# A change to a kernel

A Trainium2 kernel in Tile. Each change is traced through the code before it is run; then its result is given, and at the end why.

## The inputs

From the reference program:

~~~python
kernel_name = 'mk_seq_postln_d1_jaxref_r4_a90ee1'
~~~

The reference program's inputs, by name, type and shape:

~~~text
L0_attn_x: float32 [1, 4096, 512]
L0_attn_Wq: float32 [2048, 512]
L0_attn_Wk: float32 [512, 512]
L0_attn_Wv: float32 [512, 512]
L0_attn_Wo: float32 [512, 2048]
L0_ffn_SU_ug: float32 [512]
L0_ffn_SU_dp: float32 [2048]
L0_ffn_Wscale_ug: float32 [4096]
L0_ffn_Wscale_dp: float32 [512]
L0_ffn_W_up: float32 [2048, 512]
L0_ffn_W_gate: float32 [2048, 512]
L0_ffn_W_down: float32 [512, 2048]
~~~

## The kernel

This version passes the check below. Parts that the changes do not touch are left out, as marked.

~~~python
from contextlib import ExitStack
import numpy as np
import concourse.bass as bass
import concourse.tile as tile
from concourse import mybir
from concourse._compat import with_exitstack
F32 = mybir.dt.float32
F32R = mybir.dt.float32r
I32 = mybir.dt.int32
AF = mybir.ActivationFunctionType
ALU = mybir.AluOpType
AX = mybir.AxisListType
PSUM = bass.MemoryType.PSUM
DRAM = bass.MemoryType.DRAM
NTOK, DM, NH, KVH, HD, INTER = 4096, 512, 16, 4, 128, 2048
TB = 256
NB = NTOK // TB
EPS_DEN = 1e-6
EPS_LN = 1e-5
QA = 5
SA = 1
TAIL = 4
LAG = 1
def rsqrt_small(nc, pool, v, tag):
    n = v.shape[1]
    y = pool.tile([128, n], F32, tag=tag + "y", name=tag + "y")
    a = pool.tile([128, n], F32, tag=tag + "a", name=tag + "a")
    nc.scalar.activation(a, v, AF.Sqrt)
    nc.vector.reciprocal(y, a)
    nc.vector.tensor_tensor(a, y, y, ALU.mult)
    nc.vector.tensor_tensor(a, a, v, ALU.mult)
    nc.vector.tensor_scalar(a, a, -0.5, 1.5, ALU.mult, ALU.add)
    nc.vector.tensor_tensor(y, y, a, ALU.mult)
    return y
# ... lines 35 to 40 left out
):
    nc = tc.nc
    V, S, G, T = nc.vector, nc.scalar, nc.gpsimd, nc.tensor
    def dma(dst, src, pin=False):
        if dst.dtype == F32R:
            dst = dst.bitcast(F32)
        if src.dtype == F32R:
            src = src.bitcast(F32)
        i = nc.sync.dma_start(dst, src)
        if pin:
            tc.keep_in_program_order(i)
    cpool = ctx.enter_context(tc.tile_pool(name="cpool", bufs=1))
    wres = ctx.enter_context(tc.tile_pool(name="wres", bufs=28))
    praw = ctx.enter_context(tc.tile_pool(name="praw", bufs=3))
    pout = ctx.enter_context(tc.tile_pool(name="pout", bufs=3))
    dram = ctx.enter_context(tc.tile_pool(name="dram", bufs=1, space=DRAM))
    num_d = [dram.tile([128, KVH, 512], F32, name=f"num_d{t}") for t in range(32)]
    den_d = [dram.tile([KVH, 4, 2, 64], F32, name=f"den_d{t}") for t in range(32)]
    rec_d = [dram.tile([2048], F32, name=f"rec_d{t}") for t in range(32)]
    y_d = [dram.tile([128, DM], F32, name=f"y_d{t}") for t in range(32)]
    xs_d = [dram.tile([128, 2, 1024], F32, name=f"xs_d{b}") for b in range(NB)]
    yq_d = [[dram.tile([128, 2, 512], F32, name=f"yq_d{f}_{k}") for k in range(7)] for f in range(4)]
    was_d = [{k: dram.tile([128, 512], F32, name=f"was_d{p}{k}") for k in ("S1", "S2", "S3", "S4")} for p in range(8)]
    hop_d = [dram.tile([7, 2, 128, 8, 256], F32, name=f"hop_d{f}") for f in range(4)]
    wdop_d = [dram.tile([128, 8, 256], F32, name=f"wdop_d{k}") for k in range(7)]
    idt = cpool.tile([128, 128], F32, name="idt")
    rowm_s = cpool.tile([128, 1], F32, name="rowm_s")
    selr = cpool.tile([128, 4, 4], F32R, name="selr")
    sel32 = cpool.tile([128, 16], F32, name="sel32")
    def load_raw(src):
        raw = praw.tile([128, 512], F32, tag="raw", name="raw")
        dma(raw, src)
        return raw
    def hilo(hi, lo, src, eng=V):
        S.activation(hi, src, AF.Copy)
        eng.tensor_tensor(lo, src, hi.bitcast(F32), ALU.subtract)
    def load_w(src, pool=wres, eng=V, **kw):
        raw = load_raw(src)
        hi, lo = (pool.tile([128, 512], F32R, tag="w", name=n, **kw) for n in ("wh", "wl"))
        hilo(hi, lo, raw, eng)
        return hi, lo
    WO = []
    def load_wo(n):
        for _ in range(n):
            if len(WO) < NH - 2:
                WO.append(load_w(wo[len(WO)], eng=G if len(WO) % 2 else V))
    late = {}
    def recip(b):
        dn = pout.tile([128, 2, 16], F32, tag="dn", name="dn", bufs=2)
        for j in range(2):
            dma(dn[:, j], den_d[2 * b + j].rearrange("g h c q -> (g h c q)").rearrange("(p n) -> p n", p=128))
        V.reciprocal(dn, dn)
        for j in range(2):
            dma(rec_d[2 * b + j].rearrange("(p n) -> p n", p=128), dn[:, j])
    cur = {}
    def pre_rb(t, g, pin=False):
        rb = late["p"].tile([128, 512], F32, tag="rb", name="rb", bufs=5)
        dma(rb, rec_d[t][g * 512:(g + 1) * 512].partition_broadcast(128), pin)
        cur[t]["rb"].append(rb)
    def pre(t):
        if t in (12, 16):
            recip(NB - 2 + (t == 16))
        nt = late["p"].tile([128, 16, 128], F32, tag="nt", name="nt", bufs=2)
# ... lines 104 to 111 left out
        if t % 2 == 0:
            cur["yp"] = late["p"].tile([128, 2, DM], F32, tag="yp", name="yp", bufs=3)
        cur[t]["yp"] = cur["yp"]
        dma(cur["yp"][:, t % 2], x_n[t * 128:(t + 1) * 128])
    with ExitStack() as es:
        early = ExitStack()
        pe = early.enter_context(tc.tile_pool(name="ae", bufs=2, side="right"))
        p1 = es.enter_context(tc.tile_pool(name="a1", bufs=1))
        p2 = es.enter_context(tc.tile_pool(name="a2", bufs=2))
        p3 = es.enter_context(tc.tile_pool(name="a3", bufs=3))
        pmm = es.enter_context(tc.tile_pool(name="pmm", bufs=3, space=PSUM))
        psc = es.enter_context(tc.tile_pool(name="psc", bufs=1, space=PSUM))
        pnum = es.enter_context(tc.tile_pool(name="pnum", bufs=2, space=PSUM))
        pden = es.enter_context(tc.tile_pool(name="pden", bufs=1, space=PSUM))
        pst = es.enter_context(tc.tile_pool(name="pst", bufs=1, space=PSUM))
        ones4 = p1.tile([128, 4], F32, name="ones4")
        G.memset(ones4, 1.0)
        neg1 = p1.tile([128, 1], F32, name="neg1")
        G.memset(neg1, -1.0)
        W = {}
        blk = {}
        def weights_v(s, j):
            W["v", s, j] = load_w(wv[s, :, j * 512:(j + 1) * 512])
        def weights_k(s, g):
            W["k", s, g] = load_w(wk[2 * s + g])
        def weights_q(s, g):
            for h in range(4):
                W["q", s, g, h] = load_w(wq[8 * s + 4 * g + h])
        def load_x(n):
            b = n % NB
            hi = pe.tile([128, 4, 256], F32R, tag="xh", name="xh")
            lo = pe.tile([128, 4, 256], F32R, tag="xl", name="xl")
# ... lines 144 to 154 left out
            csb = pe.tile([128, 2, 256], F32, tag="csb", name="csb")
            dma(csb, cs[b])
            blk[n] = dict(xh=hi, xl=lo, csb=csb)
        def proj_v(n):
            s, b = divmod(n, NB)
            B = blk[n]
            ps = pmm.tile([128, 2, 256], F32, tag="mm", name="ps_v")
# ... lines 162 to 169 left out
            v32 = pe.tile([128, 2, 256], F32, tag="v32", name="v32")
            S.activation(v32, ps, AF.Copy)
            vhl = p1.tile([128, 2, 2, 256], F32R, tag="vhl", name="vhl")
# ... lines 173 to 175 left out
            vd = p2.tile([128, 2, 4, 256], F32R, tag="vd", name="vd")
# ... lines 177 to 180 left out
            vs = p1.tile([128, 2, 256], F32, tag="vs", name="vs")
# ... lines 182 to 188 left out
        def rope(ps, csb, f):
            cosb = csb[:, 0:1].to_broadcast([128, 2, 256])
            sinb = csb[:, 1:2].to_broadcast([128, 2, 256])
            sw = pe.tile([128, 2, 256], F32, tag="sw", name="sw", bufs=3)
# ... lines 193 to 197 left out
            x1 = pe.tile([128, 2, 256], F32, tag="x1", name="x1", bufs=3)
# ... lines 199 to 204 left out
        def proj(n, keys):
            B = blk[n]
            ps = pmm.tile([128, 2, 256], F32, tag="mm", name="ps_qk")
            for j, key in enumerate(keys):
                i = 0
                for k in range(4):
                    for wa, xa in ((0, "xh"), (0, "xl"), (1, "xh")):
                        T.matmul(ps[:, j], W[key][wa][:, k * 128:(k + 1) * 128], B[xa][:, k],
                                 start=i == 0, stop=i == 11)
                        i += 1
            return ps
        def proj_k(n):
            s, b = divmod(n, NB)
            B = blk[n]
            ps = proj(n, [("k", s, 0), ("k", s, 1)])
            kft = pe.tile([128, 2, 320], F32, tag="kft", name="kft")
# ... lines 221 to 225 left out
            khl = p2.tile([128, 2, 4, 2, 64], F32R, tag="khl", name="khl")
# ... lines 227 to 231 left out
            z = p2.tile([128, 2, 4], F32, tag="z", name="z")
            dz = p2.tile([128, 2, 4], F32, tag="dz", name="dz")
            for g in range(2):
                V.tensor_reduce(dz[:, g], kft[:, g, 1:257].rearrange("p (c j) -> p c j", c=4),
                                AX.X, ALU.add)
                V.tensor_tensor_scan(z[:, g], ones4, dz[:, g], blk[n - 1]["z"][:, g, 3:4] if b else 0.0,
                                     ALU.mult, ALU.add)
            V.tensor_copy(kh[:, :, :, 0], z)
            V.tensor_tensor(kl[:, :, :, 0], z, kh[:, :, :, 0].bitcast(F32), ALU.subtract)
            B.update(kft=kft, z=z, khl=khl)
        def nat_k(n):
            B = blk[n]
            kft = B["kft"]
            pt = pst.tile([128, 2, 2, 128], F32, tag="st", name="pt")
            for g in range(2):
                for j in range(2):
                    T.transpose(pt[:, g, j], kft[:, g, 1 + 128 * j:129 + 128 * j], idt)
            kfn = p1.tile([128, 2, 2, 128], F32, tag="kfn", name="kfn")
            S.activation(kfn, pt, AF.Copy)
            B["kfn"] = kfn
            B["S"] = []
        def state(n, g):
            s, b = divmod(n, NB)
            B = blk[n]
            ps = pst.tile([128, 4, 128], F32, tag="st", name="ps_s")
# ... lines 257 to 260 left out
            s32 = p3.tile([128, 4, 128], F32, tag="s32", name="s32")
            for i in (0, 2):
                if i:
                    prev = s32[:, 1:2]
                elif b:
                    prev = blk[n - 1]["S"][g][2][:, 3:4]
                else:
                    V.tensor_copy(s32[:, 0:2], ps[:, 0:2])
                    continue
                V.tensor_tensor(s32[:, i:i + 2], ps[:, i:i + 2], prev.to_broadcast([128, 2, 128]), ALU.add)
            sh = p3.tile([128, 4, 128], F32R, tag="sh", name="sh")
            sl = p3.tile([128, 4, 128], F32R, tag="sl", name="sl")
            B["S"].append((sh, sl, s32))
            yield
            S.activation(sh, s32, AF.Copy)
            yield
            V.tensor_tensor(sl, s32, sh.bitcast(F32), ALU.subtract)
        def proj_q(j):
            n, g, hp = j // 4, j // 2 % 2, j % 2
            s, b = divmod(n, NB)
            B = blk[n]
            ps = proj(n, [("q", s, g, 2 * hp), ("q", s, g, 2 * hp + 1)])
            f = yield from rope(ps, B["csb"], None)
            if hp == 0:
                B["q", g] = tuple(p3.tile([128, 4, 256], F32R, tag=t, name=t, bufs=4) for t in ("qh", "ql"))
            qh, ql = (a[:, 2 * hp:2 * hp + 2] for a in B["q", g])
            S.activation(qh, f, AF.Copy)
            yield
            V.tensor_tensor(ql, f, qh.bitcast(F32), ALU.subtract)
        def scores(j):
            n, g, p = slots[j]
            B = blk[n]
            qh, ql = B["q", g]
            pool, tag = (pmm, "mm") if j >= NQ - TAIL and j % 2 else (psc, "sc")
            ps = pool.tile([128, 2, 256], F32, tag=tag, name="ps_sc")
            for c2 in range(2):
# ... lines 297 to 302 left out
            am = p2.tile([64, 512], F32, tag="am", name="am")
            A = p3.tile([128, 2, 256], F32R, tag="A", name="A", bufs=4)
# ... lines 305 to 307 left out
            B["A", g, p] = A
            yield
            V.tensor_tensor(am, psf[0:64], Af[0:64].bitcast(F32), ALU.subtract)
            V.tensor_tensor(Af[64:128], psf[64:128], am, ALU.add)
# ... lines 312 to 315 left out
        def av(n, g, p):
            s, b = divmod(n, NB)
            B = blk[n]
            A = B.pop(("A", g, p))
            qh, ql = B["q", g]
            sh, sl, _ = B["S"][g]
            gs = slice(g * 128, (g + 1) * 128)
            if p == 0:
                B["den", g] = pden.tile([4, 256], F32, tag="den", name="ps_den")
            den = B["den", g]
            ps = pnum.tile([128, 2, 256], F32, tag="num", name="ps_num")
            for c2 in range(2):
                c = 2 * p + c2
                t = slice(64 * c, 64 * c + 64)
                ops = [(sh[:, c], qh[:, :, t]), (sh[:, c], ql[:, :, t]), (sl[:, c], qh[:, :, t]),
                       (B["vd"][:, 0, c, gs], A[:, c2]), (B["vd"][:, 1, c, gs], A[:, c2])]
                for i, (l, r) in enumerate(ops):
                    T.matmul(ps[:, c2], l, r, start=i == 0, stop=i == len(ops) - 1)
                T.matmul(den, selr[:, c], A[:, c2], start=c == 0, stop=c == 3)
            gg = 2 * s + g
            num = p3.tile([128, 4, 2, 64], F32, tag="num", name="num")
# ... lines 337 to 339 left out
            if p == 1:
                ds = pout.tile([4, 256], F32, tag="ds", name="ds", bufs=2)
# ... lines 342 to 345 left out
        def wcomb(p):
            r = {}
            for it in range(2):
                for kh in range(2):
                    x = wres.tile([128, 2, 2, 128], F32, tag="w", name="wq")
                    dma(x, wug[2 * p + it].rearrange("p (u k m) -> p u k m", u=2, k=4)[:, :, 2 * kh:2 * kh + 2])
                    r[it, kh] = x
            for key, o, a, b, op in (("S3", (0, 0), (0, 0), (1, 0), ALU.subtract), ("S1", (1, 0), (1, 0), (1, 1), ALU.add),
                                     ("S2", (1, 1), (0, 0), (1, 1), ALU.subtract), ("S4", (0, 1), (0, 1), (1, 1), ALU.add)):
                G.tensor_tensor(r[o], r[a], r[b], op)
                dma(was_d[p][key], r[o].rearrange("p u k m -> p (u k m)"))
        N = 2 * NB
        slots = [(n, g, p) for n in range(N) for g in range(2) for p in range(2)]
        NQ = len(slots)
# ... lines 360 to 370 left out
        def go(gen):
            if gen is not None:
                next(gen, None)
        def run(gen):
            for _ in gen:
                pass
# ... lines 377 to 393 left out
        for i, (n, g, p) in enumerate(slots):
            nxt = n + 1 < N
            sl = (g, p)
            r = i - 4 * (NB - 1)
            if r == -6:
# ... lines 399 to 407 left out
            if i == NQ - 3:
                early.close()
                late["s"] = ExitStack()
                late["p"] = late["s"].enter_context(tc.tile_pool(name="cl", bufs=2, side="right", reuse_waits="tile"))
                pre(0)
            go(gq)
            if sl == (0, 1):
                go(gk)
            if sl == (1, 0):
                go(gk)
            gq2 = proj_q(i + QA) if i + QA < NQ else None
            go(gq2)
            if sl == (0, 0):
                gk = proj_k(n + 1) if nxt else None
                go(gk)
                go(gs1)
                gs2 = state(n, 1)
                go(gs2)
            elif sl == (0, 1):
                gv = proj_v(n + 1) if nxt else None
                go(gv)
                go(gk)
                if n + 2 < N:
                    run(load_x(n + 2))
            elif sl == (1, 0):
                if nxt:
                    nat_k(n + 1)
            else:
                gs1 = state(n + 1, 0) if nxt else None
                go(gs1)
            go(gq)
            gsc = []
            while nsc < NQ and nsc <= i + SA + (i >= NQ - TAIL) + (i > NQ - TAIL):
                gsc.append(scores(nsc))
                go(gsc[-1])
                nsc += 1
            go(gq)
            if sl == (0, 0):
                go(gs2)
            elif sl == (0, 1):
                go(gv)
            elif sl == (1, 1):
                go(gs1)
            av(n, g, p)
            if sl == (0, 0):
                go(gs2)
            for x in gsc:
                go(x)
            gq = gq2
            if sl == (1, 0) and 3 <= n < 11:
                wcomb(n - 3)
            if sl == (1, 1):
                if NB + LAG <= n < N - 2 + LAG:
                    recip(n - NB - LAG)
                blk.pop(n - 1, None)
        pre(1)
    mid = ctx.enter_context(tc.tile_pool(name="mid", bufs=1, reuse_waits="tile"))
    sut = mid.tile([128, 4], F32, name="sut")
    wsc = mid.tile([128, 2, 16], F32, name="wsc")
    had32 = mid.tile([128, 128], F32, name="had32")
    hadr = mid.tile([128, 128], F32R, name="hadr")
    sudp = mid.tile([128, 16], F32, name="sudp")
    wsdp = mid.tile([128, DM], F32, name="wsdp")
    yop = ctx.enter_context(tc.tile_pool(name="yop", bufs=16, reuse_waits="tile"))
    def ytile(shape, dt, name):
        return yop.tile(list(shape), dt, tag="yo", name=name)
    def xtile(shape, dt, name):
        return mid.tile(list(shape), dt, tag="x4", name=name, bufs=2)
    def layer_norm(pool, xs, tag):
        n = len(xs)
        bs = pool.tile([128, n, 6], F32, tag="bs", name="bs")
        mv = pool.tile([128, n, 2], F32, tag="mv", name="mv")
        vv = pool.tile([128, n], F32, tag="vv", name="vv")
        nb = pool.tile([128, n], F32, tag="nb", name="nb")
        for j, x in enumerate(xs):
            V.bn_stats(bs[:, j], x)
            V.bn_aggr(mv[:, j], bs[:, j])
        V.tensor_scalar(vv, mv[:, :, 1], EPS_LN, None, ALU.add)
        rs = rsqrt_small(nc, pool, vv, tag)
        V.scalar_tensor_tensor(nb, mv[:, :, 0], -1.0, rs, ALU.mult, ALU.mult)
        for j, x in enumerate(xs):
            S.activation(x, x, AF.Identity, bias=nb[:, j:j + 1], scale=rs[:, j:j + 1])
    SEQ = ("a", "c", "a", "b", "a", "a", "b")
    WKEY = ("A11", "A12", "S2", "S1", "S3", "A22", "S4")
    YKEY = ("B11", "B21", "T2", "T1", "T3", "T4", "B22")
    def front(i, y2, spool, ptr, phd, alloc):
        f, c = divmod(i, 4)
        d = alloc[1]([128, 2, 4, 128], F32, "fd")
        for e in range(2):
            ps = ptr([128, 4, 128], "ps_tr")
            for k in range(4):
                T.transpose(ps[:, k], y2[e][:, k * 128:(k + 1) * 128], idt)
            for k in range(4):
                S.activation(ps[:, k], ps[:, k], AF.Copy, scale=sut[:, k:k + 1])
            hl = alloc[0]([128, 2, 4, 128], F32R, "fhl")
            hilo(hl[:, 0], hl[:, 1], ps)
            yield
            ps = phd([128, 4, 128], "ps_hd")
            T.matmul(ps, hadr, hl[:, 0], start=True, stop=False)
            T.matmul(ps, hadr, hl[:, 1], start=False, stop=True)
            pa = ps.rearrange("p (a b) m -> p a b m", b=2)
            odd = spool.tile([128, 2, 128], F32, tag="odd", name="odd", bufs=1)
            S.activation(odd, pa[:, :, 1], AF.Copy)
            da = d[:, e].rearrange("p (a b) m -> p a b m", b=2)
            V.tensor_tensor(da[:, :, 0], pa[:, :, 0], odd, ALU.add)
            V.tensor_tensor(da[:, :, 1], pa[:, :, 0], odd, ALU.subtract)
            yield
        q = alloc[0]([128, 2, 2, 2, 128], F32, "fq")
        G.tensor_tensor(q[:, 0], d[:, :, 0:2], d[:, :, 2:4], ALU.add)
        G.tensor_tensor(q[:, 1], d[:, :, 0:2], d[:, :, 2:4], ALU.subtract)
        def put(key, x):
            dma(yq_d[f][YKEY.index(key)][:, :, c * 128:(c + 1) * 128], x)
        put("B11", q[:, 0, 0])
        put("B21", q[:, 1, 0])
        put("B22", q[:, 1, 1])
        put("T3", d[:, 1, 2:4])
        yield
        tt = alloc[1]([128, 3, 2, 128], F32, "ft")
        G.tensor_tensor(tt[:, 0], q[:, 0, 1], q[:, 0, 0], ALU.subtract)
        G.tensor_tensor(tt[:, 1], tt[:, 0], q[:, 1, 1], ALU.subtract)
        G.tensor_tensor(tt[:, 2], tt[:, 1], q[:, 1, 0], ALU.add)
        put("T1", tt[:, 0])
        put("T2", tt[:, 1])
        put("T4", tt[:, 2])
    def yload(f, s):
        raw = (xtile if f else ytile)([128, 2, 512], F32, "yraw")
        dma(raw, yq_d[f][s])
        return raw
    def ysplit(s, raw):
        hi, lo = (ytile([128, 2, 512], F32R, n) for n in ("yoh", "yol"))
        if YKEY[s] == "T3":
            S.activation(hi, raw, AF.Copy, scale=-2.0)
            V.scalar_tensor_tensor(lo, raw, -2.0, hi.bitcast(F32), ALU.mult, ALU.subtract)
        else:
            hilo(hi, lo, raw)
        return hi, lo
    def step(g, n=1):
        for _ in range(n):
            if g is not None:
                next(g, None)
    YOPS = {}
    RAW, AOP = {}, {}
    def aload(n, s, x):
        p, key = n % 8, WKEY[s]
        if key[0] == "A":
            it, kh = 2 * p + (key[1] == "2"), key[2] == "2"
            dma(x, wug[it].rearrange("p (u k m) -> p u k m", u=2, k=4)[:, :, 2 * kh:2 * kh + 2])
        else:
            dma(x, was_d[p][key].rearrange("p (u k m) -> p u k m", u=2, k=2))
        RAW[n, s] = x
    def asplit(n, s):
        hi, lo = (wres.tile([128, 2, 2, 128], F32R, tag="w", name=x) for x in ("woh", "wol"))
        hilo(hi, lo, RAW.pop((n, s)))
        AOP[n, s] = (hi, lo)
    with ExitStack() as es:
        p2 = es.enter_context(tc.tile_pool(name="c2", bufs=2, reuse_waits="tile"))
        pwo = es.enter_context(tc.tile_pool(name="pwo", bufs=3, space=PSUM, reuse_waits="tile"))
        pfd = es.enter_context(tc.tile_pool(name="pfd", bufs=1, space=PSUM, reuse_waits="tile"))
        pon = es.enter_context(tc.tile_pool(name="pon", bufs=2, space=PSUM, reuse_waits="tile"))
        def norm_o(t, g):
            c = cur[t]
            rb = c["rb"][g].rearrange("p (h n) -> p h n", h=4)
            if g % 2 == 0:
                o32 = pon.tile([128, 4, 128], F32, tag="on", name="ps_on")
                V.tensor_tensor(o32, c["nt"][:, 4 * g:4 * g + 4], rb, ALU.mult)
            else:
                o32 = p2.tile([128, 4, 128], F32, tag="o32", name="o32")
                G.tensor_tensor(o32, c["nt"][:, 4 * g:4 * g + 4], rb, ALU.mult)
            hi, lo = (p2.tile([128, 4, 128], F32R, tag="o", name=n, bufs=8) for n in ("oh", "ol"))
            hilo(hi, lo, o32)
            c[g] = (hi, lo)
        load_wo(NH)
        for h in (NH - 2, NH - 1):
            w = xtile([128, 2, 512], F32R, "wx")
            hilo(w[:, 0], w[:, 1], load_raw(wo[h]))
            WO.append((w[:, 0], w[:, 1]))
        for g in range(KVH):
            norm_o(0, g)
# ... lines 586 to 594 left out
        def prep_down(qq):
            res = []
            for q in (qq, qq + 4):
                hl = []
                for j in range(2):
                    raw = praw.tile([128, 8, 64], F32, tag="raw", name="draw")
                    dma(raw, wd[q][:, 8 * j:8 * j + 8])
                    x = ytile([128, 2, 8, 64], F32R, "dhl")
                    hilo(x[:, 0], x[:, 1], raw)
                    hl.append(x)
                    yield
                a = ytile([128, 16, 64], F32, "dba")
                for j in range(2):
                    ps = pfd.tile([128, 8, 64], F32, tag="fd", name="ps_fd")
                    T.matmul(ps, hadr, hl[j][:, 0], start=True, stop=False)
                    T.matmul(ps, hadr, hl[j][:, 1], start=False, stop=True)
                    V.tensor_tensor(a[:, 8 * j:8 * j + 8], ps,
                                    wsdp[:, None, q * 64:(q + 1) * 64].to_broadcast([128, 8, 64]), ALU.mult)
                    yield
                for stp in range(4):
                    w = 1 << stp
                    b = ytile([128, 16, 64], F32, "dbb")
                    aa = a.rearrange("p (n r w) d -> p n r w d", r=2, w=w)
                    bb = b.rearrange("p (n r w) d -> p n r w d", r=2, w=w)
                    for r, op in ((0, ALU.add), (1, ALU.subtract)):
                        G.tensor_tensor(bb[:, :, r], aa[:, :, 0], aa[:, :, 1], op)
                    a = b
                    yield
                res.append(a)
            b11, b21 = (res[0].rearrange("p (i r) d -> p i r d", r=2)[:, :, r] for r in range(2))
            b12, b22 = (res[1].rearrange("p (i r) d -> p i r d", r=2)[:, :, r] for r in range(2))
            tt = [ytile([128, 2, 8, 64], F32, "dt") for _ in range(2)]
            B = {"B11": b11, "B21": b21, "B22": b22, "T3": tt[0][:, 0], "T1": tt[0][:, 1],
                 "T2": tt[1][:, 0], "T4": tt[1][:, 1]}
            fn = {"T3": (b22, b12, ALU.subtract), "T1": (b12, b11, ALU.subtract),
                  "T2": (B["T1"], b22, ALU.subtract), "T4": (B["T2"], b21, ALU.add)}
            for key in ("B11", "B21", "B22", "T3", "T1", "T2", "T4"):
                if key in fn:
                    G.tensor_tensor(B[key], *fn[key])
                dma(wdop_d[YKEY.index(key)][:, :, qq * 64:(qq + 1) * 64], B[key])
                if key in fn:
                    yield
        def prep_all():
            for qq in range(4):
                yield from prep_down(qq)
        def wo_front(i, y2):
            yield from front(i, y2, p2, lambda s, n: pfd.tile(s, F32, tag="tr", name=n),
                             lambda s, n: pfd.tile(s, F32, tag="hd", name=n), (ytile, ytile))
        gd = prep_all()
        fr = []
        raws = []
        for t in range(32):
            if t + 2 < 32:
                pre(t + 2)
            ps = pwo.tile([128, DM], F32, tag="wo", name="ps_wo")
            i = 0
            for g in range(KVH):
# ... lines 652 to 661 left out
                if t + 1 < 32:
                    norm_o(t + 1, g)
                    if t + 2 < 32:
                        pre_rb(t + 2, g)
            yp = cur[t]["yp"]
            y = yp[:, t % 2]
            V.tensor_tensor(y, ps, y, ALU.add)
            cur.pop(t)
            if t % 2:
                layer_norm(p2, [yp[:, 0], yp[:, 1]], "r1")
                for j in range(2):
                    dma(y_d[t - 1 + j], yp[:, j])
                if t < 24:
                    fr.append(wo_front(t // 2, [yp[:, 0], yp[:, 1]]))
            if t >= 1:
                step(gd, 4)
            for x in list(fr):
                step(x, 3)
            fr = fr[-2:]
            if 26 <= t:
                for s in ((t - 26,) if t < 31 else (5, 6)):
                    YOPS[s] = ysplit(s, yload(0, s))
            if t >= 29 and t < 31:
                x = late["p"].tile([128, 16, 128], F32, tag="nt", name="araw0", bufs=2)
                x = x.rearrange("p (s u k) m -> p s u k m", s=4, u=2)
                for s in range(4 * (t - 29), min(7, 4 * (t - 29) + 4)):
                    aload(0, s, x[:, s % 4])
        late["s"].close()
    pgu = ctx.enter_context(tc.tile_pool(name="pgu", bufs=2, space=PSUM, reuse_waits="tile"))
    BW = [None] * 7
    with ExitStack() as es:
        pa = es.enter_context(tc.tile_pool(name="g1", bufs=1, reuse_waits="tile"))
        def utile(name):
            return pa.tile([128, 512], F32, tag="u", name=name, bufs=16)
        def araw(name):
            return pa.tile([128, 2, 2, 128], F32, tag="ar", name=name, bufs=10)
        def ff_front(i):
            y2 = []
            for e in range(2):
                y = utile("y_nat")
                dma(y, y_d[2 * i + e])
                y2.append(y)
            yield
            yield from front(i, y2, pa, lambda s, n: pgu.tile(s, F32, tag="a", name=n, bufs=4),
                             lambda s, n: pgu.tile(s, F32, tag="a", name=n, bufs=4), (ytile, xtile))
        def load_b(s):
            RAW["b", s] = []
            for j in range(4):
                x = pa.tile([128, 2, 256], F32, tag="ar", name="braw", bufs=10)
                dma(x, wdop_d[s][:, 2 * j:2 * j + 2])
                RAW["b", s].append(x)
        def split_b(s):
            raw = RAW.pop(("b", s))
            ops = [[], []]
            for j in range(2):
                hl = [wres.tile([128, 2, 256], F32R, tag="w", name=x) for x in ("wdh", "wdl")]
                hilo(*hl, raw[j])
                for l in range(2):
                    ops[l] += [hl[l][:, 0], hl[l][:, 1]]
            hl = [ytile([128, 4, 256], F32R, x) for x in ("wdzh", "wdzl")]
            for j in range(2):
                hilo(hl[0][:, 2 * j:2 * j + 2], hl[1][:, 2 * j:2 * j + 2], raw[2 + j], G if j else V)
            for l in range(2):
                ops[l] += [hl[l][:, r] for r in range(4)]
            BW[s] = ops
        for s in range(7):
            aload(1, s, araw("A"))
        NS = 32
        yraw = []
        fr = None
        for n in range(NS):
            f, p = divmod(n, 8)
            bank, sv, c = {}, {}, {}
            def emit(u, q, x):
                if u == 1:
                    S.activation(x, x, AF.Silu)
                    c["g", q] = x
                else:
                    G.tensor_tensor(x, x, c.pop(("g", q)), ALU.mult)
                    c["h", q] = x
            if n in (1, 3, 5, 7):
                fr = ff_front(12 + n // 2)
            new = {}
            for s, tag in enumerate(SEQ):
                first = SEQ.index(tag) == s
                wh, wl = AOP.pop((n, s))
                yh, yl = YOPS[s]
                for u in (1, 0):
                    if first:
                        bank[tag, u] = pgu.tile([128, 512], F32, tag=tag, name="ps_" + tag, bufs=4 if tag == "a" else 2)
                    ps = bank[tag, u]
                    i = 0
                    for k in range(2):
                        for w, y in ((wh, yh), (wh, yl), (wl, yh)):
                            T.matmul(ps, w[:, u, k], y[:, k], start=first and i == 0, stop=i == 5,
                                     skip_group_check=not first)
                            i += 1
                    it = 2 * p + (s >= 4 and s < 6)
                    sc = wsc[:, u, it:it + 1]
                    if s in (0, 2, 4):
                        x = pa.tile([128, 512], F32, tag="sv", name="sv", bufs=6)
                        S.activation(x, ps, AF.Copy, scale=sc)
                        sv[s, u] = x
                    if s in (1, 4, 6):
                        src, k, q = {1: (ps, 0, 0), 4: (bank.get(("b", u)), 4, 3), 6: (ps, 2, 1)}[s]
                        x = utile("cc")
                        V.scalar_tensor_tensor(x, src, sc, sv[k, u], ALU.mult, ALU.add)
                        emit(u, q, x)
                    if s == 5:
                        if u == 1:
                            x = utile("sg")
                            S.activation(x, ps, AF.Silu, scale=sc)
                            c["g", 2] = x
                        else:
                            x = c.pop(("g", 2))
                            V.scalar_tensor_tensor(x, ps, sc, x, ALU.mult, ALU.mult)
                            c["h", 2] = x
                if n + 1 < NS:
                    asplit(n + 1, s)
                if n + 2 < NS:
                    aload(n + 2, s, araw("A"))
                if p == 7:
                    if f < 3:
                        if s == 0:
                            yraw = [yload(f + 1, 0)]
                        if s < 6:
                            yraw.append(yload(f + 1, s + 1))
                        new[s] = ysplit(s, yraw[s])
                    else:
                        if s == 0:
                            load_b(0)
                            load_b(1)
                        split_b(s)
                        if s + 2 < 7:
                            load_b(s + 2)
                step(fr)
            YOPS.update(new)
            H = {"A11": c["h", 0], "A12": c["h", 2], "A21": c["h", 1], "A22": c["h", 3]}
            def put(key):
                dma(hop_d[f][WKEY.index(key)].rearrange("j p i t -> p j i t")[:, :, p],
                    H[key].rearrange("p (j t) -> p j t", j=2))
            for key in ("A11", "A12", "A22"):
                put(key)
            for key, x0, x1, op in (("S1", "A21", "A22", ALU.add), ("S3", "A11", "A21", ALU.subtract),
                                    ("S2", "S3", "A22", ALU.subtract), ("S4", "A12", "S2", ALU.add)):
                H[key] = utile("h" + key)
                G.tensor_tensor(H[key], H[x0], H[x1], op)
                put(key)
    with ExitStack() as es:
        pd = es.enter_context(tc.tile_pool(name="d1", bufs=2, reuse_waits="tile"))
        units = [(f, jp) for f in range(4) for jp in range(2)]
        order = [(n, s) for n in range(len(units)) for s in range(7)]
        for n in range(1, len(units)):
            order.remove((n, 0))
            order.insert(order.index((n - 1, 5)), (n, 0))
        HR, HOP, YN, bank = {}, {}, {}, {}
        def h_load(n, s):
            f, jp = units[n]
            HR[n, s] = []
            for qd in range(4):
                raw = pd.tile([128, 2, 256], F32, tag="hr", name="hraw", bufs=8)
                dma(raw, hop_d[f][s, jp, :, 2 * qd:2 * qd + 2])
                HR[n, s].append(raw)
            if s == 0:
                YN[n] = []
                for half in range(2):
                    y = (pd.tile([128, 2, 512], F32, tag="yn", name="yres") if half else
                         xtile([128, 2, 512], F32, "yres"))
                    for j in range(2):
                        dma(y[:, j], y_d[8 * f + 2 * (2 * jp + j) + half])
                    YN[n].append(y)
        def h_split(n, s):
            HOP[n, s] = []
            for qd, raw in enumerate(HR.pop((n, s))):
                hi, lo = (pd.tile([128, 2, 256], F32R, tag="ad", name=x, bufs=20) for x in ("hah", "hal"))
                hilo(hi, lo, raw, G if qd == 1 or (qd == 3 and s % 2) else V)
                HOP[n, s].append((hi, lo))
        def finish(n, half):
            f, jp = units[n]
            y = YN[n][half]
            layer_norm(pd, [y[:, 0], y[:, 1]], "r2")
            for j in range(2):
                t = 8 * f + 2 * (2 * jp + j) + half
                dma(out[t * 128:(t + 1) * 128], y[:, j])
        h_load(*order[0])
        h_load(*order[1])
        h_split(*order[0])
        for idx, (n, s) in enumerate(order):
            if idx + 2 < len(order):
                h_load(*order[idx + 2])
            if idx + 1 < len(order):
                h_split(*order[idx + 1])
            tag = SEQ[s]
            first = SEQ.index(tag) == s
            if first:
                bank[n, tag] = pgu.tile([128, 2, 256], F32, tag=tag, name="ps_d" + tag, bufs=4 if tag == "a" else 2)
            ps = bank[n, tag]
            ops = HOP.pop((n, s))
            i = 0
            for ip in range(8):
                qd, r = divmod(ip, 2)
                for j in range(2):
                    js = slice(j * 128, (j + 1) * 128)
                    for al, bl in ((0, 0), (0, 1), (1, 0)):
                        T.matmul(ps[:, j], ops[qd][al][:, r, js], BW[s][bl][ip], start=first and i == 0, stop=i >= 45,
                                 skip_group_check=True)
                        i += 1
            y0, y1 = YN[n]
            lo, hi = slice(0, 256), slice(256, 512)
            def acc(y, cols, src):
                V.tensor_tensor(y[:, :, cols], src, y[:, :, cols], ALU.add)
            if s in (0, 1):
                acc(y0, lo, ps)
            elif s == 2:
                acc(y0, hi, ps)
            elif s == 4:
                acc(y1, hi, ps)
                acc(y1, hi, bank[n, "b"])
            elif s == 5:
                acc(y1, lo, ps)
                finish(n, 1)
            elif s == 6:
                acc(y0, hi, ps)
                finish(n, 0)
def _layout(inp):
# ... lines 887 to 891 left out
    arr["x_n"] = c(x)
    tk = lambda w, n: c(np.asarray(w).reshape(n, 128, 4, 128).transpose(0, 3, 2, 1)).reshape(n, 128, 512)
    arr["wq"] = tk(inp["L0_attn_Wq"], NH)
    arr["wk"] = tk(inp["L0_attn_Wk"], KVH)
# ... lines 896 to 903 left out
    inv = f(1.0) / np.power(f(10000.0), np.arange(0, HD, 2, dtype=f) / f(HD))
    fr = np.outer(np.arange(NTOK, dtype=f), inv.astype(f)).astype(f)
    co, si = np.cos(fr).T, np.sin(fr).T
    cs = np.stack([np.concatenate([co, co], 0), np.concatenate([-si, si], 0)], axis=1)
    arr["cs"] = c(cs.reshape(128, 2, NB, TB).transpose(2, 0, 1, 3)).astype(f)
    arr["ident"] = np.eye(128, dtype=f)
    h = np.ones((1, 1), f)
    for _ in range(7):
        h = np.block([[h, h], [h, -h]])
    arr["had"] = c(h.astype(f))
    arr["sel"] = c(np.tile(np.eye(4, dtype=f).reshape(1, 16), (128, 1)))
    r = np.ones((128, 1), f)
    r[0] = r[64] = 0
    arr["rowm"] = r
    return arr
_ORDER = ["x_t", "x_n", "wq", "wk", "wv", "wo", "su_ug", "su_dp", "ws_ug", "ws_dp", "wug", "wd",
          "cs", "ident", "had", "sel", "rowm"]
def kernel(**inputs):
# ... lines 922 to 926 left out
    for name in _ORDER:
        a = np.ascontiguousarray(lay[name])
        arrays[f"in_{name}_dram"] = a
        args.append(nc.dram_tensor(f"in_{name}_dram", a.shape, mybir.dt.from_np(a.dtype), kind="ExternalInput").ap())
    args.append(nc.dram_tensor("out_0_dram", (NTOK, DM), F32, kind="ExternalOutput").ap())
    with tile.TileContext(nc, schedule_with_timeline_sim=True) as tc:
        kernel_body(tc, *args)
    r = _run(nc, [arrays], core_ids=[0])
    return r.results[0]["out_0_dram"].reshape(1, NTOK, DM)
~~~

## The check

Each version is built for the chip and then run in the instruction-level simulator with its race detector on. The run must end, and the outputs must be finite and agree with the reference within bounds. A version can fail by a data race, a semaphore race, a deadlock, NaN or inf, wrong values, a read of memory that it has not written, or a refusal by the build. The simulator fills memory that was never written with NaN and refuses most reads of bytes that still belong to an earlier tile. Tile gives a tile its slot at its first write; tiles of one tag take their slots in the order in which the code first writes them, while other ready work may be reordered; a deadlock over slots is found when the kernel is built.

## Change 1, to the kernel above

~~~diff
--- before.py
+++ after.py
@@ -454,8 +454,8 @@
             for x in gsc:
                 go(x)
             gq = gq2
-            if sl == (1, 0) and 3 <= n < 11:
-                wcomb(n - 3)
+            if sl == (1, 0) and 18 <= n < 26:
+                wcomb(n - 18)
             if sl == (1, 1):
                 if NB + LAG <= n < N - 2 + LAG:
                     recip(n - NB - LAG)
@@ -517,6 +517,7 @@
         G.tensor_tensor(q[:, 1], d[:, :, 0:2], d[:, :, 2:4], ALU.subtract)
         def put(key, x):
             dma(yq_d[f][YKEY.index(key)][:, :, c * 128:(c + 1) * 128], x)
+        yield
         put("B11", q[:, 0, 0])
         put("B21", q[:, 1, 0])
         put("B22", q[:, 1, 1])
@@ -526,6 +527,7 @@
         G.tensor_tensor(tt[:, 0], q[:, 0, 1], q[:, 0, 0], ALU.subtract)
         G.tensor_tensor(tt[:, 1], tt[:, 0], q[:, 1, 1], ALU.subtract)
         G.tensor_tensor(tt[:, 2], tt[:, 1], q[:, 1, 0], ALU.add)
+        yield
         put("T1", tt[:, 0])
         put("T2", tt[:, 1])
         put("T4", tt[:, 2])
@@ -669,18 +671,19 @@
             cur.pop(t)
             if t % 2:
                 layer_norm(p2, [yp[:, 0], yp[:, 1]], "r1")
-                for j in range(2):
-                    dma(y_d[t - 1 + j], yp[:, j])
+                ylast = yp
                 if t < 24:
                     fr.append(wo_front(t // 2, [yp[:, 0], yp[:, 1]]))
+            if t % 2 == 0 and t or t == 31:
+                for j in range(2):
+                    dma(y_d[t - t % 2 - 2 * (t < 31) + j], ylast[:, j])
             if t >= 1:
                 step(gd, 4)
             for x in list(fr):
                 step(x, 3)
-            fr = fr[-2:]
-            if 26 <= t:
-                for s in ((t - 26,) if t < 31 else (5, 6)):
-                    YOPS[s] = ysplit(s, yload(0, s))
+            fr = fr[-3:]
+            if 24 <= t < 31:
+                YOPS[t - 24] = ysplit(t - 24, yload(0, t - 24))
             if t >= 29 and t < 31:
                 x = late["p"].tile([128, 16, 128], F32, tag="nt", name="araw0", bufs=2)
                 x = x.rearrange("p (s u k) m -> p s u k m", s=4, u=2)
@@ -688,13 +691,43 @@
                     aload(0, s, x[:, s % 4])
         late["s"].close()
     pgu = ctx.enter_context(tc.tile_pool(name="pgu", bufs=2, space=PSUM, reuse_waits="tile"))
+    rp = ctx.enter_context(tc.tile_pool(name="rp", bufs=10, reuse_waits="tile"))
     BW = [None] * 7
+    HR, HOP, YN, bank = {}, {}, {}, {}
+    units = [(f, jp) for f in range(4) for jp in range(2)]
+    def h_load(n, s):
+        f, jp = units[n]
+        HR[n, s] = []
+        for qd in range(4):
+            raw = rp.tile([128, 2, 256], F32, tag="ar", name="hraw")
+            dma(raw, hop_d[f][s, jp, :, 2 * qd:2 * qd + 2])
+            HR[n, s].append(raw)
+    def load_b(s):
+        RAW["b", s] = []
+        for j in range(4):
+            x = rp.tile([128, 2, 256], F32, tag="ar", name="braw")
+            dma(x, wdop_d[s][:, 2 * j:2 * j + 2])
+            RAW["b", s].append(x)
+    def split_b(s):
+        raw = RAW.pop(("b", s))
+        ops = [[], []]
+        for j in range(2):
+            hl = [wres.tile([128, 2, 256], F32R, tag="w", name=x) for x in ("wdh", "wdl")]
+            hilo(*hl, raw[j])
+            for l in range(2):
+                ops[l] += [hl[l][:, 0], hl[l][:, 1]]
+        hl = [ytile([128, 4, 256], F32R, x) for x in ("wdzh", "wdzl")]
+        for j in range(2):
+            hilo(hl[0][:, 2 * j:2 * j + 2], hl[1][:, 2 * j:2 * j + 2], raw[2 + j], G if j else V)
+        for l in range(2):
+            ops[l] += [hl[l][:, r] for r in range(4)]
+        BW[s] = ops
     with ExitStack() as es:
         pa = es.enter_context(tc.tile_pool(name="g1", bufs=1, reuse_waits="tile"))
         def utile(name):
             return pa.tile([128, 512], F32, tag="u", name=name, bufs=16)
         def araw(name):
-            return pa.tile([128, 2, 2, 128], F32, tag="ar", name=name, bufs=10)
+            return rp.tile([128, 2, 2, 128], F32, tag="ar", name=name)
         def ff_front(i):
             y2 = []
             for e in range(2):
@@ -704,30 +737,10 @@
             yield
             yield from front(i, y2, pa, lambda s, n: pgu.tile(s, F32, tag="a", name=n, bufs=4),
                              lambda s, n: pgu.tile(s, F32, tag="a", name=n, bufs=4), (ytile, xtile))
-        def load_b(s):
-            RAW["b", s] = []
-            for j in range(4):
-                x = pa.tile([128, 2, 256], F32, tag="ar", name="braw", bufs=10)
-                dma(x, wdop_d[s][:, 2 * j:2 * j + 2])
-                RAW["b", s].append(x)
-        def split_b(s):
-            raw = RAW.pop(("b", s))
-            ops = [[], []]
-            for j in range(2):
-                hl = [wres.tile([128, 2, 256], F32R, tag="w", name=x) for x in ("wdh", "wdl")]
-                hilo(*hl, raw[j])
-                for l in range(2):
-                    ops[l] += [hl[l][:, 0], hl[l][:, 1]]
-            hl = [ytile([128, 4, 256], F32R, x) for x in ("wdzh", "wdzl")]
-            for j in range(2):
-                hilo(hl[0][:, 2 * j:2 * j + 2], hl[1][:, 2 * j:2 * j + 2], raw[2 + j], G if j else V)
-            for l in range(2):
-                ops[l] += [hl[l][:, r] for r in range(4)]
-            BW[s] = ops
         for s in range(7):
             aload(1, s, araw("A"))
         NS = 32
-        yraw = []
+        yraw, late_puts = [], []
         fr = None
         for n in range(NS):
             f, p = divmod(n, 8)
@@ -739,8 +752,8 @@
                 else:
                     G.tensor_tensor(x, x, c.pop(("g", q)), ALU.mult)
                     c["h", q] = x
-            if n in (1, 3, 5, 7):
-                fr = ff_front(12 + n // 2)
+            if n in (1, 2, 4, 5):
+                fr = ff_front(12 + (1, 2, 4, 5).index(n))
             new = {}
             for s, tag in enumerate(SEQ):
                 first = SEQ.index(tag) == s
@@ -776,60 +789,59 @@
                             x = c.pop(("g", 2))
                             V.scalar_tensor_tensor(x, ps, sc, x, ALU.mult, ALU.mult)
                             c["h", 2] = x
+                if n and s in (1, 2, 3):
+                    for _ in range(3):
+                        if late_puts:
+                            late_puts.pop(0)()
                 if n + 1 < NS:
                     asplit(n + 1, s)
                 if n + 2 < NS:
                     aload(n + 2, s, araw("A"))
                 if p == 7:
                     if f < 3:
-                        if s == 0:
-                            yraw = [yload(f + 1, 0)]
-                        if s < 6:
-                            yraw.append(yload(f + 1, s + 1))
                         new[s] = ysplit(s, yraw[s])
+                        if s < 5:
+                            yraw.append(yload(f + 1, s + 2))
                     else:
                         if s == 0:
                             load_b(0)
                             load_b(1)
-                        split_b(s)
-                        if s + 2 < 7:
-                            load_b(s + 2)
+                        if s in (1, 3, 5):
+                            split_b(s // 2)
+                        if s == 1:
+                            load_b(2)
+                        if s == 5:
+                            h_load(0, 0)
                 step(fr)
+            if p == 6 and f < 3:
+                yraw = [yload(f + 1, 0), yload(f + 1, 1)]
             YOPS.update(new)
             H = {"A11": c["h", 0], "A12": c["h", 2], "A21": c["h", 1], "A22": c["h", 3]}
-            def put(key):
+            def put(key, f=f, p=p, H=H):
                 dma(hop_d[f][WKEY.index(key)].rearrange("j p i t -> p j i t")[:, :, p],
                     H[key].rearrange("p (j t) -> p j t", j=2))
-            for key in ("A11", "A12", "A22"):
-                put(key)
+            late_puts = [lambda k=k, put=put: put(k) for k in ("A11", "A12", "A22", "S1", "S3", "S2", "S4")]
             for key, x0, x1, op in (("S1", "A21", "A22", ALU.add), ("S3", "A11", "A21", ALU.subtract),
                                     ("S2", "S3", "A22", ALU.subtract), ("S4", "A12", "S2", ALU.add)):
                 H[key] = utile("h" + key)
                 G.tensor_tensor(H[key], H[x0], H[x1], op)
-                put(key)
+        for put in late_puts:
+            put()
     with ExitStack() as es:
         pd = es.enter_context(tc.tile_pool(name="d1", bufs=2, reuse_waits="tile"))
-        units = [(f, jp) for f in range(4) for jp in range(2)]
         order = [(n, s) for n in range(len(units)) for s in range(7)]
         for n in range(1, len(units)):
             order.remove((n, 0))
             order.insert(order.index((n - 1, 5)), (n, 0))
-        HR, HOP, YN, bank = {}, {}, {}, {}
-        def h_load(n, s):
+        def y_load(n):
             f, jp = units[n]
-            HR[n, s] = []
-            for qd in range(4):
-                raw = pd.tile([128, 2, 256], F32, tag="hr", name="hraw", bufs=8)
-                dma(raw, hop_d[f][s, jp, :, 2 * qd:2 * qd + 2])
-                HR[n, s].append(raw)
-            if s == 0:
-                YN[n] = []
-                for half in range(2):
-                    y = (pd.tile([128, 2, 512], F32, tag="yn", name="yres") if half else
-                         xtile([128, 2, 512], F32, "yres"))
-                    for j in range(2):
-                        dma(y[:, j], y_d[8 * f + 2 * (2 * jp + j) + half])
-                    YN[n].append(y)
+            YN[n] = []
+            for half in range(2):
+                y = (pd.tile([128, 2, 512], F32, tag="yn", name="yres") if half else
+                     xtile([128, 2, 512], F32, "yres"))
+                for j in range(2):
+                    dma(y[:, j], y_d[8 * f + 2 * (2 * jp + j) + half])
+                YN[n].append(y)
         def h_split(n, s):
             HOP[n, s] = []
             for qd, raw in enumerate(HR.pop((n, s))):
@@ -843,14 +855,21 @@
             for j in range(2):
                 t = 8 * f + 2 * (2 * jp + j) + half
                 dma(out[t * 128:(t + 1) * 128], y[:, j])
-        h_load(*order[0])
+        h_split(*order[0])
         h_load(*order[1])
-        h_split(*order[0])
+        load_b(3)
+        y_load(0)
         for idx, (n, s) in enumerate(order):
+            if idx + 1 < len(order):
+                h_split(*order[idx + 1])
+            if n == 0 and s + 3 < 7:
+                split_b(s + 3)
             if idx + 2 < len(order):
                 h_load(*order[idx + 2])
-            if idx + 1 < len(order):
-                h_split(*order[idx + 1])
+            if n == 0 and s + 4 < 7:
+                load_b(s + 4)
+            if s == 3 and n + 1 < len(units):
+                y_load(n + 1)
             tag = SEQ[s]
             first = SEQ.index(tag) == s
             if first:
~~~

### Trace

1. The hunks, in order.
- `wcomb` moves from n=3..10 to n=18..25 (`wres` tag "w", `was_d`).
- `front` gains two yields.
- The `y_d` store goes through `ylast`, one step later (tag "yp", 3 slots).
- `fr[-3:]` replaces `fr[-2:]`, and `YOPS` fills at t=24..30 (tag "yo", 16 slots).
- New pool `rp` (tag "ar", 10 slots of 2 KiB) stays open to the end; `h_load`, `load_b` and `split_b` move up. `pd` loses "hr" (8 slots) and `g1` loses "ar".
- `ff_front` starts at n=1,2,4,5.
- `hop_d` puts are queued in `late_puts`.
- `yraw` loads earlier, `split_b` is spread over two phases, and `y_load` is split off.

2. `wcomb`: are four "w" slots free at n=18..25? The q and k weights of one s are 10 pairs, and wv adds pairs through `weights_v`. The lines that issue these loads and early `load_wo` calls (399 to 407) are left out, so the count cannot be finished. The readers of `was_d` come only from `aload(0, ...)` at t=29, after n=25, so the data is present.

3. `ylast`: at t=2 the store goes to `y_d[0]` and `y_d[1]`; at t=30 to 28 and 29; at t=31 to 30 and 31. All 32 are covered. At even t, `pre(t + 2)` takes a "yp" slot while t and t-2 are live, which makes three of three. The tile of t-4 was stored at iteration t-2. This closes, and `late["s"].close()` comes after t=31.

4. `front` now has 4 + 1 + 1 + 1 = 7 yields, so 8 segments. In the Wo phase `step(x, 3)` runs segments 1-3 at t, 4-6 at t+1 and 7-8 at t+2. The last front (t=23) ends at t=25, and `fr[-3:]` keeps it. "yo" at t=25: d, q, tt, four split tiles and one raw make 8 of 16. At t=30: 14 split tiles plus one raw make 15. `prep_all` has 4 × 20 yields at 4 per t, so it ends by about t=21. Closed.

5. `ff_front` adds one yield of its own, giving 9 segments. Does each generator get nine calls? `step(fr)` runs once per s, seven times per n. At n=1 calls 1..7 reach the loads, then segments 1..6 of `front`, stopping at the yield after `put("T3", ...)`. At n=2, `fr = ff_front(13)` replaces it. Segments 7 and 8, which hold `put("T1")`, `put("T2")` and `put("T4")` for i=12, never run. At n=4 and 5 the same befalls i=14. Generators 13 and 15 get a second n and finish. Before the change there were 7 segments for at least 14 calls.

6. Consequence: `yq_d[3]` keys T1, T2 and T4, columns 0..127 and 256..383, have no writer. `yload(3, s)`, through `yload(f + 1, ...)` with f=2, reads all 512 columns. So if the kernel runs, never-written DRAM (NaN fill) is read. That is certain on every schedule.

7. "ar" slots: at n=31, s=0 loads 8. At s=1 4 go and 4 come; at s=3 4 go; at s=5 the last 4 go, then `h_load(0, 0)` takes 4. In the last phase `load_b(3)` and `h_load(order[1])` make 8, and each trip frees 8 before taking 8. Never above 10, so no deadlock. `split_b(6)` runs at (0,3), before BW[6] is used.

8. `y_load(n + 1)` at s=3: x4 holds 2 and yn holds 2. `finish(n-1, 0)` precedes (n,1), so both are free in time. `late_puts`: 7 closures bound by default arguments drain at s=1,2,3 of the next n, and the rest after the loop. `hop_d[0]` is complete before `h_load(0, 0)`.

9. Space in the last phase, since `rp` outlives `g1`. Bytes per partition:
- cpool: 512 + 32 + 64 + 64 = 672.
- wres: 28 × 2048 = 57344. praw: 6144.
- pout: dn 256, ds 2048, so 2304.
- mid: 32 + 128 + 512 + 512 + 64 + 2048, plus x4 8192, so 11488.
- yop: 16 × 4096 = 65536.

The sum is 143488. Adding rp 20480 gives 163968. In `d1`, "ad" is 20 × 2048 = 40960, giving 204928; "yn" 2 × 4096 = 8192 gives 213120; the norm tiles (bs, mv, vv, nb, r2y, r2a, two slots each, 32-byte padding) add 448. Total 213568.

10. What is the limit? The Trainium skill's SBUF page gives 224 KiB active less 16 KiB of descriptor scratch, about 208 KiB, or 212992 bytes. 213568 is over by 576. Does padding cause this? Unpadded, the small tiles shrink by about 300 bytes, leaving about 213270, still over. Before the change the same phase held 16384 of "hr" in place of 20480, so 209472, which fits. The old `g1` sum is 143488 + 32768 + 20480 + 12288 + 1024 = 210048, which also fits. The unseen lines of `kernel` could set another scratch size; they are left out.

11. PSUM: `pgu` keeps tags a (4), b (2) and c (2), 8 banks, and nothing is added. `rp` is in SBUF. No change of engine or operand kind was found in the moved lines.

12. Weighing. Two faults stand. The space overrun of the last phase is met when the kernel is built, before anything runs; it rests on the 208 KiB figure. The lost generator segments are certain on every schedule but come only in the run, as a read of unwritten `yq_d[3]` that carries NaN. The forecast is refusal by the build for lack of SBUF space; should the space happen to suffice, the unwritten read would fail the check instead.

Verdict before the run: the build refuses it (chance of passing: 3 in 100).

### Result

The version was refused by the build.

~~~text
ValueError: Not enough space for pool "d1" with 48.4375 kb per partition, max_allocated=0 in MemoryType.SB. There was 47.71875 kb per partition left
  Pool allocated at kernel.py:831
  line 952, in kernel: kernel_body(tc, *args)
~~~

## Trying a fix

Step 9 counted this: its `d1` total, 40960 + 8192 + 448 = 49600 bytes, is the message's 48.4375 kb; 47.71875 kb is 48864, so 736 are missing. One "ad" slot gives 2048. Step 5's lost segments of `ff_front` stand behind it and are mended too.

~~~diff
--- before.py
+++ after.py
@@ -754,4 +754,5 @@
                     c["h", q] = x
             if n in (1, 2, 4, 5):
+                step(fr, 2)
                 fr = ff_front(12 + (1, 2, 4, 5).index(n))
             new = {}
@@ -846,5 +847,5 @@
             HOP[n, s] = []
             for qd, raw in enumerate(HR.pop((n, s))):
-                hi, lo = (pd.tile([128, 2, 256], F32R, tag="ad", name=x, bufs=20) for x in ("hah", "hal"))
+                hi, lo = (pd.tile([128, 2, 256], F32R, tag="ad", name=x, bufs=19) for x in ("hah", "hal"))
                 hilo(hi, lo, raw, G if qd == 1 or (qd == 3 and s % 2) else V)
                 HOP[n, s].append((hi, lo))
~~~

`d1` falls to 46.4375 kb, under 47.71875. One split feeds the matmuls while the next is written, so "ad" needs 16 of 19 slots. `step(fr, 2)` supplies calls 8 and 9 for fronts 12 and 14; it does nothing on None or a finished generator, and "x4" keeps its write order. The main risk is the unprinted use of "w" slots around `wcomb` at n=18..25, which this refusal came too early to test. Chance of passing: 79 in 100.

The patched version passed the check.

The run confirms that `d1` fits and that the patched version passes; it was not run on a chip. The patch cures the space fault for the check, at the price of one spare "ad" slot. `step(fr, 2)` was not tested alone, so it is not proven; it runs the last two segments of fronts 12 and 14 back to back, giving up the spread there. One slot less in `rp`, whose printed peak is 8 of 10, would also free enough.

## Why change 1 failed

The pools open at one time share one space per partition, and a pool that does not fit in what is left is refused when the kernel is built. In the kernel before the change, "ar" lay in `g1`, which closed before `d1` opened, and gave its bytes back. The change opened `rp` with `ctx.enter_context`, so 20480 bytes stay where "hr" had held 16384.

The second fault has its own rule: a generator must be stepped to its end before the last reference to it is dropped, here by binding its name to another, or the stores in its last segments are never issued. Before the change each front had seven segments and at least two values of n, which give at least fourteen calls, so even one value of n would have been enough. The two new yields make nine segments, and the new starts leave fronts 12 and 14 one value of n, which gives seven calls. No run showed what the lost stores alone would do.

On a chip. The build refuses this version, so no program exists and nothing reaches a chip.

The trace in hindsight. Steps 9 and 10 decided it: the bytes of `d1` counted in step 9 are exact, and the result settles step 10's doubt over the limit.

False steps:
- Step 10, "over by 576": the message gives 736. The 160 bytes between are not in the printed sums.
- Step 2, "come only from `aload(0, ...)` at t=29": S3 and S4 are read at t=30, and `aload(1, s, araw("A"))` and later calls read `was_d` too, all after n=25.
- Step 7, "each trip frees 8 before taking 8": this holds for the first three trips. At (0,3) 8 go and 4 come, then 4 and 4. The bound of 10 stands.

Step 2 left the "w" count open over left-out lines; the patched version passed with `wcomb` at n=18..25, so the slots sufficed. Step 5's count holds.

To carry over. When a change moves a tag into a pool that outlives its old one, add up every later phase in bytes with that pool still open, not only the phase that used the tag before.
